# A change to a kernel

A Trainium2 kernel in raw Bass. Each change is traced through the code before it is run; then its result is given, and at the end why.

## The inputs

From the reference program:

~~~python
kernel_name = 'mk_decoder_preln_d1_seqx_r4_104d21'
~~~

The reference program's inputs, by name, type and shape:

~~~text
x: float32 [8, 512, 256]
ctx_1024: float32 [8, 512, 256]
mask_BxSxS2_ik1: int32 [8, 512, 512]
L0_attn_ln_g: float32 [256]
L0_attn_ln_b: float32 [256]
L0_attn_w_qkvb: float32 [256, 1024]
L0_attn_b_qkvb: float32 [1024]
L0_attn_w_out: float32 [256, 256]
L0_attn_b_out: float32 [256]
L0_xattn_gamma: float32 [256]
L0_xattn_beta: float32 [256]
L0_ffn_ln_g: float32 [256]
L0_ffn_ln_b: float32 [256]
L0_ffn_w1: float32 [1024, 256]
L0_ffn_w2: float32 [256, 1024]
~~~

## The kernel

This version passes the check below. Parts that the changes do not touch are left out, as marked.

~~~python
import math
from contextlib import ExitStack
import numpy as np
import concourse.bass as bass
from concourse import mybir
F32 = mybir.dt.float32
BF16 = mybir.dt.bfloat16
I32 = mybir.dt.int32
ALU = mybir.AluOpType
ACT = mybir.ActivationFunctionType
AX = mybir.AxisListType
P = 128
B, S, D = 8, 512, 256
NH, HD = 16, 16
NW = S // P
NT = B * NW
DC = D // P
FF = 1024
FC = FF // P
# ... lines 20 to 26 stand in the diff
LN_EPS = 1e-5
NORM_EPS = 1e-6
NEG = -9000000000000000.0
ROUND = 12582912.0
BITS = 31
BLOCK = (18, 17)
SAMPLES, SAMPLE, SAMPLE_EVERY = (5, 8), (48, 96), (48, 256)
# ... lines 34 to 41 left out
X_GROUPS = [(0, 2), (2, 8), (8, 14), (14, NCK)]
# ... lines 43 to 45 left out
ORDER = [(0, 0), (0, 1), (0, 2), (1, 0), (1, 1), (1, 2), (0, 3), (1, 3)] + [(b, w) for b in range(2, B) for w in range(NW)]
# ... lines 47 to 80 left out
    at = np.float32(1.0 - 0.005) * np.float32(n - 1)
# ... lines 82 to 84 left out
class Chain:
    def __init__(self, engine, sem):
        self.engine, self.sem, self.k = engine, sem, 0
    def issue(self, instruction):
        self.k += 1
        instruction.then_inc(self.sem, 1)
        return self.k
    def need(self, place):
        self.engine.wait_ge(self.sem, place)
    def __call__(self, instruction):
        self.need(self.issue(instruction))
    def restart(self):
        self.engine.sem_clear(self.sem)
        self.k = 0
def decoder(nc, x, ctx, mask, ln_g, ln_b, w_qkvb, b_qkvb, w_out, b_out, x_gamma, x_beta,
# ... lines 100 to 105 left out
    with ExitStack() as stack:
        def sb(name, shape, dt=F32):
            return stack.enter_context(nc.sbuf_tensor(name, shape, dt))
        def sem(name):
            return stack.enter_context(nc.semaphore(name))
# ... lines 111 to 132 left out
        columns = sb("columns", [P, 6 * DC])
# ... lines 134 to 141 left out
        at = [0]
# ... lines 143 to 150 left out
        after_loads = at[0]
        wraw = [arena[:, k * 2 * FF:(k + 1) * 2 * FF].rearrange("p (c n) -> p c n", c=(FC, DC)[k]) for k in range(2)]
        at[0] = after_loads
        cbuf = take(NH * 48)
        sq = take(CW)
# ... lines 156 to 161 stand in the diff
        prod = take(1024)
        PF = [PR[:, 0:1024], take(1024)]
        red = take(128)
        assert at[0] - third >= NW * (D + S)
        sexp_flat, kexp_flat, wq_flat = take(NH * P), take(NH // 2 * P), take(DC * 4 * D)
        sexp = sexp_flat.rearrange("p (h n) -> p h n", h=NH)
        kexp = kexp_flat.rearrange("p (b n) -> p b n", b=NH // 2)
# ... lines 169 to 174 left out
        for c0, m0 in ((third, third + NW * D), (betas_at, betas_at + 4 * CW + NH * P)):
# ... lines 176 to 185 left out
        at[0] = 0
# ... lines 187 to 194 left out
        at[0] = 0
        padded = take_work(9 * 2 * CW).rearrange("p (r z) -> p r z", z=2 * CW)
        kq = [padded[:, 2 * k + 1, :] for k in range(4)]
# ... lines 198 to 200 left out
        qe = take_work(2 * CW).rearrange("p (f e t) -> p f e t", f=DC, e=2)
        ust = take_work(2 * D).rearrange("p (e n) -> p e n", e=2)
# ... lines 203 to 206 left out
        at[0] = 0
# ... lines 208 to 238 left out
        two, two_g = a_few(2), a_few(2)
# ... lines 240 to 242 left out
        at[0] = 0
# ... lines 244 to 264 left out
        ps = [stack.enter_context(nc.psum_tensor(f"ps{k}", [P, 512], F32)) for k in range(4)]
# ... lines 266 to 272 left out
        (consts, dve, pool_own, tern_ready, tern_T, tern_out, abs_ready, abs_sum,
         stat_ready, biases_ready, factors_ready, rounded, bounded, x_sums) = [sem(n) for n in (
             "consts dve pool_own tern_ready tern_T tern_out abs_ready abs_sum "
             "stat_ready biases_ready factors_ready rounded bounded x_sums").split()]
        w_in, vec_in, vec_T, vec_ready, wo_in, wraw_in, const_in = (
            sem(n) for n in "w_in vec_in vec_T vec_ready wo_in wraw_in const_in".split())
        x_in = [sem(f"x_in{k}") for k in range(len(X_GROUPS))]
        xs_in = [sem(f"xs_in{k}") for k in range(4)]
        (u_done, ut_ready, far_used, pre2, prod1, prod2, sexp_dve, kt_ready, rn_ready, k_ready, c_ready, x_done) = [
            sem(n) for n in ("u_done ut_ready far_used pre2 prod1 prod2 sexp_dve kt_ready rn_ready k_ready c_ready "
                             "x_done").split()]
        (sexp_act, upd_out, ust_ready, kexp_ready, att_out, kraw_ready, oT_ready, dq_ready, beta_ready, nT_ready, qe_ready,
         xn_ready, xr_ready) = [sem(n) for n in (
             "sexp_act upd_out ust_ready kexp_ready att_out kraw_ready oT_ready dq_ready beta_ready nT_ready qe_ready "
             "xn_ready xr_ready").split()]
        (s_mm, uT_mm, g1_mm, g2_mm, ret_mm, rn_T, att_mm, k_mm, q_mm, beta_mm, n_mm, o_mm, w_mm, xn_T) = [
            sem(n) for n in ("s_mm uT_mm g1_mm g2_mm ret_mm rn_T att_mm k_mm q_mm beta_mm n_mm o_mm w_mm "
                             "xn_T").split()]
        att_masked, xb_ready, seeded, half_masked, pool_chain = (sem(n) for n in "att_masked xb_ready seeded half_masked pool_chain".split())
        ctx_in = [sem(f"ctx_in{k}") for k in range(4)]
        (ctx_T, ctxT_ready, q_ready, q_T, qT_ready, logit_mm, logit_ready, prob_ready,
         prob_T, probT_ready, pv_ready, y_ready) = [sem(n) for n in (
             "ctx_T ctxT_ready q_ready q_T qT_ready logit_mm logit_ready prob_ready "
             "prob_T probT_ready pv_ready y_ready").split()]
        (hq_ready, hq_T, hqT_ready, up_mm, act_own, gabs,
         gr_ready, gc_ready, ga_ready, gd_ready, down_mm, out_ready, stored) = [sem(n) for n in (
# ... lines 299 to 305 stand in the diff
         h_ready, h_last, habs_ready, cand_taken) = [sem(n) for n in (
             "means_known squares_known q_known yn_known hn_known hn_ready xbeta_ready y_scaled x2_ready h_scaled "
             "h_ready h_last habs_ready cand_taken").split()]
        found = sem("found")
        part = [sem(f"part{k}") for k in range(2)]
        whole = [sem(f"whole{k}") for k in range(2)]
        slow_part = [sem(f"slow_part{k}") for k in range(2)]
        slow_whole = [sem(f"slow_whole{k}") for k in range(2)]
        slow_own = [sem(f"slow_own{k}") for k in range(2)]
        scale_ready = [sem(f"scale_ready{k}") for k in range(2)]
# ... lines 316 to 319 left out
        def logit_bank(n):
            return (ps[1][:, :], psG[:, 512:1024], ps[0][:, :])[n % 3]
# ... lines 322 to 336 left out
        def load_x(engine, k, b):
            first, last = X_GROUPS[k]
            rows = x[b:b + 1, first * CT:last * CT, :].rearrange("a (n t) d -> t (a n) d", t=CT)
            engine.dma_start(xc[b * CT:(b + 1) * CT, first:last, :], rows).then_inc(x_in[k], 16)
        @block.sync
        def _(sp):
# ... lines 343 to 358 left out
            for j in range(NCK):
# ... lines 360 to 364 left out
                if j == NCK - 2:
                    sp.wait_ge(ret_mm, NCK)
                    for t, vec in ((xg_s, x_gamma), (xb_s, x_beta), (fg_s, f_g), (fb_s, f_b)):
                        sp.dma_start(t[:, :], everywhere(vec)).then_inc(const_in, 16)
                if j == NCK - 1:
                    sp.wait_ge(u_done, NCK)
                    context(2)
                sp.wait_ge(x_done, j + 1)
                for b in range(B):
                    sp.dma_start(xs[c * CT:(c + 1) * CT, w * B + b, :], xc[b * CT:(b + 1) * CT, j, :]).then_inc(xs_in[w], 16)
            sp.wait_ge(o_mm, NCK)
# ... lines 376 to 386 left out
        def _(pool):
# ... lines 388 to 390 left out
            G.memset(ones[:, :], 1.0).then_inc(consts, 1)
            pool.wait_ge(pool_own, 2)
            blocks = block16[:, :].rearrange("p (h i) -> p h i", h=NH // DC)
            G.affine_select(out=blocks, in_=blocks, compare_op=ALU.is_ge, fill=0.0, base=0,
                            pattern=[[-HD, NH // DC], [0, HD]], channel_multiplier=1).then_inc(pool_own, 1)
            pool.wait_ge(pool_own, 3)
            G.affine_select(out=blocks, in_=blocks, compare_op=ALU.is_ge, fill=0.0, base=HD - 1,
                            pattern=[[HD, NH // DC], [0, HD]], channel_multiplier=-1).then_inc(consts, 1)
            G.affine_select(out=ident[:, :], in_=ident[:, :], compare_op=ALU.not_equal, fill=1.0,
                            base=0, pattern=[[-1, P]], channel_multiplier=1).then_inc(consts, 1)
            pool.wait_ge(consts, 3)
            G.tensor_copy(ident_b[:, :], ident[:, :]).then_inc(consts, 1)
            G.memset(cbuf, 0.0).then_inc(consts, 1)
            for k in range(5):
                G.memset(padded[:, 2 * k, :], 0.0).then_inc(consts, 1)
            G.memset(kexp.rearrange("p b n -> p (b n)"), 0.0).then_inc(consts, 1)
            G.memset(sexp.rearrange("p h n -> p (h n)"), 0.0).then_inc(consts, 1)
            G.memset(ust.rearrange("p e n -> p (e n)"), 0.0).then_inc(consts, 1)
            G.memset(G3, 0.0).then_inc(consts, 1)
            pool.wait_ge(consts, 14)
# ... lines 411 to 425 stand in the diff
                ss, root, length = nrm
                own(G.tensor_scalar(length, ss, NORM_EPS * NORM_EPS, None, ALU.max))
                own(G.tensor_tensor(root, length, half, ALU.pow))
                pool.wait_ge(rn_T, m)
                G.tensor_copy(rn_wide.rearrange("p (h d) -> p h d", d=HD),
                              root.rearrange("p (h a) -> p h a", a=1).broadcast_to([P, NH, HD])).then_inc(rn_ready, 1)
            def x_added(j):
                pool.wait_ge(mixed_out, j + 1)
# ... lines 434 to 439 left out
            def row_norms(w):
                cols = slice(w * B, (w + 1) * B)
# ... lines 442 to 444 left out
                G.tensor_tensor(qs[:, cols], qs[:, cols], qr[:, cols], ALU.mult).then_inc(q_known, 1)
# ... lines 446 to 503 left out
            def roots(first, end, root, gain, floor, shift, ready):
# ... lines 505 to 507 left out
                G.tensor_tensor(shift[:, first:end], s1[:, first:end], root[:, first:end], ALU.mult).then_inc(ready, 1)
# ... lines 509 to 542 left out
        def _(act):
            A = nc.scalar
            def state(j):
                act.wait_ge(s_mm, j)
                for heads in (slice(0, NH // 2), slice(NH // 2, NH)):
                    for r in range(2, 4):
                        rows = slice(32 * r, 32 * r + 32)
                        for e in range(2):
                            cols = slice(32 * r + HD * e, 32 * r + HD * e + HD)
# ... lines 552 to 555 left out
            def updates_out(j):
                act.wait_ge(u_done, j + 1)
                act.wait_ge(uT_mm, j)
                A.activation(upd.rearrange("p (h t) -> p h t", t=CT),
                             cbuf.rearrange("p (h s) -> p h s", s=48)[:, :, 0:CT], ACT.Copy).then_inc(upd_out, 1)
            def updates_turned(j):
                act.wait_ge(uT_mm, j + 1)
                act.wait_ge(o_mm, j)
                for e in range(2):
                    last = A.activation(ust[:, e, :].rearrange("p (h e d) -> p e h d", e=2, d=HD)[:, e],
                                        update_bank(j)[:, 0:D].rearrange("p (h e d) -> p e h d", e=2, d=HD)[:, e], ACT.Copy)
                last.then_inc(ust_ready, 1)
            def keys_spread(j):
                act.wait_ge(kt_ready, j + 1)
                act.wait_ge(s_mm, j)
                for r in range(4):
                    rows = slice(32 * r, 32 * r + 32)
# ... lines 573 to 583 stand in the diff
                for f in range(DC):
                    A.activation(kq[m % 4][:, f * P:(f + 1) * P], ps[1][:, f * P:(f + 1) * P], ACT.Identity,
                                 bias=bcol[:, DC + f:DC + f + 1])
                    last = A.activation(sq[:, f * P:(f + 1) * P], ps[1][:, f * P:(f + 1) * P], ACT.Square,
                                        bias=bcol[:, DC + f:DC + f + 1])
                last.then_inc(kraw_ready, 1)
            def key_sums_out(m):
                act.wait_ge(n_mm, m + 1)
                act.wait_ge(rn_ready, m)
                A.activation(nrm[0], ps[1][:, 0:NH], ACT.Copy, scale=-1.0).then_inc(seeded, 1)
            def key_copied_out(m):
                act.wait_ge(k_ready, m + 1)
                A.activation(ps[1][:, CW:2 * CW], kq[m % 4][:, 0:CW], ACT.Copy).then_inc(key_copied, 1)
            def mixed_copied(j):
                act.wait_ge(w_mm, j + 1)
                act.wait_ge(x_done, j)
                A.activation(mixed_s, ps[2][:, 0:D], ACT.Copy).then_inc(mixed_out, 1)
            def outputs_turned(j):
                act.wait_ge(o_mm, j + 1)
                act.wait_ge(w_mm, j)
                A.activation(oT.rearrange("p (h t) -> p h t", t=CT),
                             psR[j % 2][:, :].rearrange("p (h k t) -> p h k t", k=2, t=CT)[:, :, 1], ACT.Copy, scale=-1.0).then_inc(oT_ready, 1)
            def queries(m):
                act.wait_ge(q_mm, m + 1)
                for f in range(DC):
                    last = A.activation(kq[m % 4][:, CW + f * P:CW + (f + 1) * P], ps[2][:, f * P:(f + 1) * P], ACT.Identity,
                                        bias=bcol[:, f:f + 1])
                last.then_inc(dq_ready, 1)
            def betas(m):
                act.wait_ge(beta_mm, m + 1)
                for f in range(DC):
                    last = A.activation(beta[m % 4][:, f * P:(f + 1) * P], ps[0][:, f * P:(f + 1) * P], ACT.Sigmoid,
                                        bias=bcol[:, 3 * DC + f:3 * DC + f + 1])
                last.then_inc(beta_ready, 1)
            def scaled_by_feature(m):
                act.wait_ge(xn_T, m + 1)
                for c in range(DC):
                    last = A.activation(nT[m % 4][:, c, :], ps[0][:, c * P:(c + 1) * P], ACT.Identity,
# ... lines 622 to 628 stand in the diff
                                        ACT.Copy, scale=nparity[:, e:e + 1])
                last.then_inc(qe_ready, 1)
            def normed_x(i):
                act.wait_ge(stat_ready, [a <= i < b for a, b in STAT_GROUPS].index(True) + 1)
                if i >= 2:
# ... lines 634 to 641 left out
            def input_sums(k):
                first = 8 + 3 * k
# ... lines 644 to 651 left out
            def input_squares(k):
                first = 8 + 3 * k
# ... lines 654 to 684 left out
            def weights_turned(q):
                act.wait_ge(tern_T, q + 1)
                if q < 2:
                    A.activation(w1t[:, q, :], ps[q][:, :].bitcast(BF16), ACT.Copy).then_inc(tern_out, 1)
                else:
                    A.activation(flat(w2t[:, 4 * (q - 2):4 * (q - 2) + 4, :]), psT[q - 2].bitcast(BF16), ACT.Copy).then_inc(tern_out, 1)
            def row_sums(i):
# ... lines 692 to 695 left out
                A.activation(scrap[i % 2], xs[:, i, :], ACT.Copy, accum_out=s1[:, i:i + 1]).then_inc(act_own, 1)
            def row_means(w):
                act.wait_ge(act_own, (w + 1) * B)
                A.activation(qs[:, w * B:(w + 1) * B], s1[:, w * B:(w + 1) * B], ACT.Copy, scale=-1.0 / D).then_inc(means_known, 1)
# ... lines 700 to 727 left out
            def context_whole(b, c):
                act.wait_ge(ctx_T, DC * b + c + 1)
                A.activation(ctxT[b][:, c, :], context_bank(b, c), ACT.Copy).then_inc(ctxT_ready, 1)
            def context_piece(b, p):
# ... lines 732 to 734 left out
                A.activation(ctxT[b % 2][:, p // 2, p % 2 * D:p % 2 * D + D], piece_bank, ACT.Copy).then_inc(ctxT_ready, 1)
# ... lines 736 to 753 left out
            def query_turned(n):
# ... lines 755 to 757 left out
                A.activation(flat(nT[n % 2][:, :, :]), query_bank(n), ACT.Copy, scale=-1.0 / math.sqrt(D)).then_inc(qT_ready, 1)
# ... lines 759 to 764 left out
            def probabilities_turned(n):
# ... lines 766 to 768 left out
                A.activation(probT[n % 2], ps[prob_bank(n)][:, :], ACT.Copy).then_inc(probT_ready, 1)
# ... lines 770 to 790 left out
            def exists(i):
                return 0 <= i < NCK
# ... lines 793 to 797 left out
            act.wait_ge(consts, 1)
# ... lines 799 to 817 left out
            act.wait_ge(consts, CONSTS)
            early_tiles = iter(range(2 * B))
            for j in range(NCK + 1):
# ... lines 821 to 835 left out
                if j >= 1 and exists(j + 2):
                    key_sums_out(j + 2)
                if j == NCK:
# ... lines 839 to 842 left out
                if exists(j):
                    early_work(j)
                    early_stats(j)
                    for _ in range(QUERIES_AT.get(j, 0)):
                        early_query(next(early_tiles))
                    attention_out(j, 0)
                    attention_out(j, 1)
                if exists(m + 2):
# ... lines 851 to 858 stand in the diff
                    queries(m)
                    if j == 0:
                        input_sums(0)
                    if j < MOMENT_SLOTS:
                        input_squares(j)
                    betas(m)
                    keys(m)
                if m == NCK:
                    act.wait_ge(squares_known, 3 * B)
                    A.activation(scrap[0][:, 0:1], ones[:, 0:1], ACT.Exp)
                if exists(j - 1):
                    mixed_copied(j - 1)
                if j == NCK - 1:
# ... lines 872 to 906 left out
            def quantised(i):
# ... lines 908 to 910 left out
                A.activation(hq[i % 2][:, :], absb[i % 2][:, :], ACT.Copy, bias=-ROUND).then_inc(hq_ready, 1)
            def turned(i):
# ... lines 913 to 915 left out
                A.activation(hqT[i % 2][:, :], psT[i % 2].bitcast(BF16), ACT.Copy).then_inc(hqT_ready, 1)
            def gelu(i, f):
                n = i * FC + f
                act.wait_ge(up_mm, n + 1)
                A.activation(gT[:, n * 512:(n + 1) * 512], ps[n % 3][:, :], ACT.Gelu, scale=deq[:, 0:1]).then_inc(gabs, 1)
# ... lines 921 to 953 left out
        def _(v):
# ... lines 955 to 1029 left out
            def solve(j, between):
# ... lines 1031 to 1034 left out
                for t in range(1, CT):
# ... lines 1036 to 1042 left out
                    elif t % 4 == 2:
                        a = t // 4
                        part = prod[:, 0:NH * 8].rearrange("p (h t s) -> p h t s", t=2, s=4)
# ... lines 1046 to 1054 left out
                    else:
                        n, a = (8, 0) if t == 8 else (4, t // 8)
                        src = far if n == 8 else g2h[:, :, a].rearrange("p h (t s) -> p h t s", s=4)
                        part = prod[:, 0:NH * n * n].rearrange("p (h t s) -> p h t s", t=n, s=n)
# ... lines 1059 to 1073 left out
            def keys_normed(m):
                v.wait_ge(rn_T, m + 1)
                if m >= 2:
                    v.wait_ge(kraw_ready, min(m + 2, NCK))
# ... lines 1078 to 1112 left out
            def far_products(m):
                v.wait_ge(k_ready, m + 1)
                if m >= 2:
                    v.wait_ge(g1_mm, 2 * (m - 1))
                    v.wait_ge(key_copied, m - 1)
# ... lines 1118 to 1120 left out
            def near_products(m):
                v.wait_ge(g2_mm, m)
                v.wait_ge(k_ready, m + 1)
                if m >= 2:
                    v.wait_ge(key_copied, m - 1)
# ... lines 1126 to 1131 left out
            def state(j):
                v.wait_ge(s_mm, j)
                v.wait_ge(ret_mm, j)
                for heads in (slice(0, NH // 2), slice(NH // 2, NH)):
                    for r in range(2):
                        rows = slice(32 * r, 32 * r + 32)
# ... lines 1138 to 1142 left out
            def keys_turned(m):
                v.wait_ge(kexp_ready, m)
                V.transpose(kt, kq[m % 4][:, 0:CW]).then_inc(kt_ready, 1)
# ... lines 1146 to 1215 left out
            def exists(i):
                return 0 <= i < NCK
# ... lines 1218 to 1227 left out
            V.tensor_copy(columns[:, :], ps[2][:, 0:6 * DC]).then_inc(vec_ready, 1)
            v.wait_ge(vec_ready, 1)
            v.wait_ge(consts, CONSTS)
# ... lines 1231 to 1339 left out
            def narrowed(k, n_cand, hi, lo):
                values, n_kept = cand[:, 0:n_cand], n_cand // KEPT * 8
                c_f = c_i[:, :].bitcast(F32)
                for s in range(SAMPLES[k]):
                    first = s * SAMPLE_EVERY[k]
                    done = own.issue(V.max(ranks[:, 8 * s:8 * s + 8], cand[:, first:first + SAMPLE[k]]))
                own.need(done)
                V.tensor_reduce(acc2[:, 0:1], ranks[:, 0:8 * SAMPLES[k]].rearrange("p (s e) -> p s e", e=8)[:, :, 7:8],
                                AX.XY, ALU.add).then_inc(part[k], 1)
# ... lines 1349 to 1360 left out
                for e in range(EDGES):
                    V.tensor_scalar(edge_marks[:, e * n_cand:(e + 1) * n_cand], values, edge[:, e:e + 1], None,
                                    ALU.is_ge, ALU.add, accum_out=counts[:, e:e + 1]).then_inc(part[k], 1)
# ... lines 1364 to 1383 left out
                for r in range(ROUNDS[k]):
# ... lines 1385 to 1387 left out
                    for e in range(3):
                        V.tensor_scalar(marks[e][:, 0:n_kept], kept_k, trial[r % 2][:, e:e + 1], None, ALU.is_ge, ALU.add,
                                        accum_out=shares[:, e:e + 1]).then_inc(part[k], 1)
# ... lines 1391 to 1419 left out
            def in_last_block(k, kept_k):
                n_kept = kept_k.shape[1]
                V.tensor_scalar(marks[0][:, 0:n_kept], kept_k, upper, None, ALU.is_ge, ALU.add,
                                accum_out=shares[:, 0:1]).then_inc(part[k], 1)
                own(V.scalar_tensor_tensor(cand2[:, 0:n_kept], kept_k, upper, kept_k, ALU.is_lt, ALU.mult))
                own(V.max(tops, cand2[:, 0:n_kept]))
                V.tensor_tensor(top2[:, 1:2], top2[:, 1:2], tops[:, 2:3], ALU.max).then_inc(part[k], 1)
# ... lines 1427 to 1432 left out
                V.tensor_reduce(row3[0:1, 0:2], at_place, AX.X, ALU.max).then_inc(part[k], 1)
# ... lines 1434 to 1436 left out
            def at_found(k, kept_k, hi, lo):
                n_kept = kept_k.shape[1]
                V.tensor_scalar(marks[0][:, 0:n_kept], kept_k, two[:, 0:1], None, ALU.is_ge, ALU.add,
                                accum_out=shares[:, 0:1]).then_inc(part[k], 1)
                own(V.scalar_tensor_tensor(cand2[:, 0:n_kept], kept_k, two[:, 0:1], kept_k, ALU.is_lt, ALU.mult))
                V.tensor_reduce(tops[:, 0:1], cand2[:, 0:n_kept], AX.X, ALU.max).then_inc(part[k], 1)
                v.wait_ge(whole[k], 3 + ROUNDS[k])
                own.issue(V.tensor_scalar(keep_i, psX[:, 3 * P:3 * P + 1], float(hi - lo), wanted, ALU.add, ALU.is_ge))
                V.tensor_reduce(row3[0:1, 0:2], psX[0:1, 0:2 * P].rearrange("p (a n) -> p a n", a=2), AX.X,
                                ALU.max).then_inc(part[k], 1)
# ... lines 1447 to 1454 left out
            def quantile(k, src, per_part, n_cand, negative_reach):
# ... lines 1456 to 1462 left out
                V.scalar_tensor_tensor(flag2[:, k:k + 1], lowv[:, :], negative_reach, flag[:, k:k + 1],
                                       ALU.is_le, ALU.max).then_inc(part[k], 1)
                v.wait_ge(part[k], EDGES + 3 * ROUNDS[k] + 5)
# ... lines 1466 to 1544 left out
        def _(pe):
            M = nc.tensor
            def ternary_sums():
                pe.wait_ge(abs_ready, 8)
                pe.wait_ge(far_used, 12)
                M.matmul(psG[:, 896:904], ones[:, :], wabs[:, :], start=True, stop=True).then_inc(abs_sum, 1)
            def weights_turned(q):
                if q == 0:
                    pe.wait_ge(tern_ready, 8)
                for r in range(8):
                    if q < 2:
                        bank, block = ps[q][:, :], w1q[:, r, q * P:(q + 1) * P]
                    else:
                        bank, block = psT[q - 2], w2q[:, r % 2, (4 * (q - 2) + r // 2) * P:(4 * (q - 2) + r // 2 + 1) * P]
                    last = M.transpose(bank.bitcast(BF16)[:, r * P:(r + 1) * P], block, ident_b[:, :])
                last.then_inc(tern_T, 1)
            def state(j):
                pe.wait_ge(kexp_ready, j + 1)
                for b in range(NH // 2):
                    if b % 4 == 0:
                        pe.wait_ge(ut_ready, 2 * j + 1 + b // 4)
                    last = M.matmul(psS[:, b * 64:b * 64 + 64], kexp[:, b, :], utm[:, b * 64:b * 64 + 64],
                                    start=j == 0 and b == 0, stop=True, skip_group_check=True)
# ... lines 1568 to 1574 stand in the diff
                last.then_inc(uT_mm, 1)
            def near_gram(m):
                pe.wait_ge(prod2, m + 1)
                if m >= 1:
                    pe.wait_ge(far_used, m)
                M.matmul(psG[:, 0:512], block16[:, :], PR[:, 1024:1536], start=True, stop=True)
                M.matmul(psG[:, 512:896], block16[:, :], PR[:, 1536:1920], start=True, stop=True).then_inc(g2_mm, 1)
            def far_gram(m, f):
                pe.wait_ge(prod1, m + 1)
                pe.wait_ge(pre2, m + 1)
                M.matmul(psG[:, f * 512:(f + 1) * 512], block16[:, :], PF[m % 2][:, f * 512:(f + 1) * 512],
                         start=True, stop=True).then_inc(g1_mm, 1)
            def retrieval(m):
                pe.wait_ge(k_ready, m + 1)
                pe.wait_ge(dq_ready, m + 1)
                first = 2 * (m % 4)
                rows = padded[:, first:first + 3, :].rearrange("p z (k h t) -> p h z k t", k=2, t=CT)
                into = psR[m % 2][:, :].rearrange("p (h k t) -> p h k t", k=2, t=CT)
                for h in range(NH):
                    if h % (NH // 2) == 0:
                        pe.wait_ge(sexp_dve, 2 * m - 1 + h // (NH // 2))
                        pe.wait_ge(sexp_act, 2 * m - 1 + h // (NH // 2))
                    a, b = 1 if h == 0 else 0, 2 if h == NH - 1 else 3
                    last = M.matmul(into[:, h - 1 + a:h - 1 + b], sexp[:, h, :], rows[:, h, a:b],
                                    start=False, stop=True, skip_group_check=True)
                last.then_inc(ret_mm, 1)
            def norms_turned(m):
                pe.wait_ge(rn_ready, m + 1)
                pe.wait_ge(k_ready, m)
                if m == 14:
                    pe.wait_ge(factors_ready, 1)
# ... lines 1606 to 1623 stand in the diff
                    first = s * D + f * P
                    for c in range(DC):
                        last = M.matmul(out[:, f * P:(f + 1) * P], wq_s[:, c, first:first + P], nT[m % 4][:, c, :],
                                        start=c == 0, stop=c == DC - 1)
                last.then_inc(sem, 1)
            def queries(m):
                pe.wait_ge(dq_ready, m)
                pe.wait_ge(nT_ready, m + 1)
                project(ps[2], m, 0, q_mm)
            def betas(m):
                project(ps[0], m, 3, beta_mm)
            def keys(m):
                pe.wait_ge(seeded, m)
                project(ps[1], m, 1, k_mm)
            def values(m):
                into = psR[m % 2][:, :].rearrange("p (f b k t) -> p f k b t", f=DC, k=2, t=CT)
                for f in range(DC):
                    first = 2 * D + f * P
                    for c in range(DC):
                        last = M.matmul(into[:, f, 0], wq_s[:, c, first:first + P], nT[m % 4][:, c, :].rearrange("p (b t) -> p b t", t=CT),
                                        start=f == 0 and c == 0, stop=c == DC - 1, skip_group_check=True)
                if m == 0:
                    last.then_inc(ret_mm, 1)
            def key_sums(m):
                pe.wait_ge(kraw_ready, m + 1)
                pick = block16[:, :].rearrange("p (h d) -> p h d", d=HD)[:, :, 0]
# ... lines 1650 to 1673 stand in the diff
                    last = M.matmul(ps[2][:, 0:D], oT[:, c * P:(c + 1) * P], wo_s[:, c, :], start=c == 0, stop=c == DC - 1)
                last.then_inc(w_mm, 1)
            def turn(m):
                pe.wait_ge(xn_ready, m + 1)
                pe.wait_ge(beta_ready, m)
                for c in range(DC):
                    last = M.transpose(ps[0][:, c * P:(c + 1) * P], xn[m % 2][:, c * P:(c + 1) * P], ident[:, :])
                last.then_inc(xn_T, 1)
            def context_whole(b, c):
                pe.wait_ge(ctx_in[b], 32)
                if b == 0:
                    pe.wait_ge(far_used, NCK)
                else:
                    pe.wait_ge(mixed_out, NCK - 1)
                for u in range(NW):
                    last = M.transpose(context_bank(b, c)[:, u * P:(u + 1) * P], ctx_s[b][:, u, c * P:(c + 1) * P], ident[:, :])
# ... lines 1690 to 1697 left out
            def query(n):
                if n in EARLY:
                    pe.wait_ge(q_early, len(EARLY))
                    rows = y[:, ORDER[n][1] * B + ORDER[n][0], :]
                else:
                    k = LATE.index(n)
                    pe.wait_ge(q_ready, k + 1)
                    rows = xn[k % 2][:, :]
# ... lines 1706 to 1710 left out
            def logits(n):
# ... lines 1712 to 1714 left out
                if n == 0:
                    pe.wait_ge(k_ready, NCK)
                elif n == 2:
                    pe.wait_ge(ust_ready, NCK)
# ... lines 1719 to 1723 left out
            def probabilities(n):
                pe.wait_ge(prob_ready, n + 1)
                if n == 1:
                    pe.wait_ge(mixed_out, NCK)
# ... lines 1728 to 1744 left out
            def exists(i):
                return 0 <= i < NCK
            pe.wait_ge(consts, 1)
            for _ in range(30):
                M.matmul(psX[:, 0:P], ones[:, :], ones[:, :], start=True, stop=True)
            pe.wait_ge(consts, 4)
            pe.wait_ge(vec_in, 48)
            M.transpose(ps[2][:, 0:6 * DC], vector_rows, ident[0:6 * DC, 0:6 * DC]).then_inc(vec_T, 1)
# ... lines 1753 to 1773 left out
            pe.wait_ge(consts, CONSTS)
            pe.wait_ge(wo_in, 32)
            for j in range(NCK + 1):
# ... lines 1777 to 1782 left out
                if j >= 2 and exists(j):
# ... lines 1784 to 1786 left out
                if exists(j - 1):
                    updates_turned(j - 1)
                if j >= 1 and exists(j):
                    retrieval(j)
                if j >= 1 and exists(j + 2):
                    pe.wait_ge(prod2, j + 2)
                    key_sums(j + 2)
                if j == NCK:
                    logits(1)
                    query(2)
                    context_whole(1, 0)
# ... lines 1798 to 1829 stand in the diff
                    if j == 0:
                        values(1)
                    keys(m)
                if exists(j - 1):
                    mixed(j - 1, m)
                if j == NCK - 1:
# ... lines 1836 to 1855 left out
            def combine(part_s, whole_s):
                with pe.Fori(0, BITS + 1) as r:
                    pe.wait_ge(part_s, r + 1)
                    M.matmul(psX[:, 0:1], ones[:, :], acc2[:, 0:1], start=True, stop=True).then_inc(whole_s, 1)
# ... lines 1860 to 1864 left out
                M.matmul(psX[:, 0:2], ones[0:1, :], row2b[0:1, :], start=True, stop=True).then_inc(whole_s, 1)
            def quantile(k):
                pe.wait_ge(part[k], 1)
                M.matmul(psX[:, 0:1], ones[:, :], acc2[:, 0:1], start=True, stop=True).then_inc(whole[k], 1)
                pe.wait_ge(part[k], 1 + EDGES)
                M.matmul(psX[:, 0:EDGES], ones[:, :], counts, start=True, stop=True).then_inc(whole[k], 1)
                for r in range(ROUNDS[k]):
                    pe.wait_ge(part[k], 4 + EDGES + 3 * r)
                    M.matmul(psX[:, 0:3], ones_b, shares[:, 0:3], start=True, stop=True).then_inc(whole[k], 1)
                pe.wait_ge(part[k], 3 + EDGES + 3 * ROUNDS[k])
# ... lines 1875 to 1880 left out
                pe.wait_ge(part[k], 4 + EDGES + 3 * ROUNDS[k])
                M.matmul(psX[:, 0:len(columns)], ones[0:1, :], row3[0:1, 0:len(columns)], start=True, stop=True).then_inc(whole[k], 1)
                pe.wait_ge(part[k], EDGES + 3 * ROUNDS[k] + 5)
# ... lines 1884 to 1907 left out
            def up_by_token(i, f):
# ... lines 1909 to 1911 left out
                for c in range(DC):
                    first = c * 512 + r * P
# ... lines 1914 to 1931 left out
            for n in range(NT):
# ... lines 1933 to 1937 left out
                for f in range(FC):
                    first = f * 512 + r * P
# ... lines 1940 to 1957 left out
~~~

## The check

Each version is built for the chip and then run in the instruction-level simulator with its race detector on. The run must end, and the outputs must be finite and agree with the reference within bounds. A version can fail by a data race, a semaphore race, a deadlock, NaN or inf, wrong values, a read of memory that it has not written, or a refusal by the build. The simulator fills memory that was never written with NaN and refuses most reads of bytes that still belong to an earlier tile. The race detector takes semaphore waits and drains, with what follows from them, as order. Queue order serves between TensorE's matmuls and transposes, except in the row-tile case below; on another engine it does not order a compute instruction's write after an earlier compute instruction's read, whatever the distance. It also counts as data races, when nothing orders them, two engines on one PSUM bank and 32-partition quadrant, reads included; two matmuls from different row tiles of one tiling mode into one bank and quadrant; and two Pool instructions in which different Q7 cores both read or both write the same 16 partitions, the cores being counted from each operand's start partition. A wait on an engine's compute instruction covers its earlier compute instructions. Most reads of SBUF or PSUM bytes last written under another tensor's name are refused, padding included.

## Change 1, to the kernel above

~~~diff
--- before.py
+++ after.py
@@ -20,7 +20,8 @@
 CT = 16
 NCK = S // CT
 CW = NH * CT
-CONSTS = 16
+HALF = P // 2
+CONSTS = 17
 SEED = float(0x5F3759DF)
 SEG = 128
 H_SEG = 256
@@ -156,6 +157,8 @@
         betas_at = at[0]
         beta = [take(CW) for _ in range(4)]
         attn = [take(NH * P) for _ in range(2)]
+        same_half = attn[0][:, NH * HALF:NH * HALF + HALF]
+        all_pairs = attn[1][:, NH * HALF:NH * HALF + P]
         PR = take(1920)
         third = at[0]
         G2, G3, G4 = take(512), take(512), take(128)
@@ -299,7 +302,7 @@
              "hq_ready hq_T hqT_ready up_mm act_own gabs "
              "gr_ready gc_ready ga_ready gd_ready down_mm out_ready stored").split()]
         yn_ready, hr_ready, hs_ready, tok_mm, picked, cand_ready = [sem(n) for n in "yn_ready hr_ready hs_ready tok_mm picked cand_ready".split()]
-        mixed_out, key_copied = sem("mixed_out"), sem("key_copied")
+        mixed_out, key_copied, first_out = sem("mixed_out"), sem("key_copied"), sem("first_out")
         last_known, q_early, att_moments, hid_moments, last_moments, xbeta_late = [
             sem(n) for n in "last_known q_early att_moments hid_moments last_moments xbeta_late".split()]
         (means_known, squares_known, q_known, yn_known, hn_known, hn_ready, xbeta_ready, y_scaled, x2_ready, h_scaled,
@@ -411,15 +414,25 @@
             g3 = G3.rearrange("p (q t s) -> p q t s", t=2, s=4)
             for t in range(2):
                 G.memset(g3[:, :, t, 2 + t], 1.0).then_inc(consts, 1)
+            G.memset(all_pairs, 1.0).then_inc(half_masked, 1)
+            pool.wait_ge(half_masked, 1)
+            G.affine_select(out=all_pairs, in_=all_pairs, compare_op=ALU.is_ge, fill=0.0, base=0,
+                            pattern=[[1, P]], channel_multiplier=-1).then_inc(half_masked, 1)
+            pool.wait_ge(half_masked, 2)
+            blocks = all_pairs.rearrange("p (b t) -> p b t", t=CT)
+            G.affine_select(out=blocks, in_=blocks, compare_op=ALU.is_ge, fill=0.0, base=0,
+                            pattern=[[-CT, B], [0, CT]], channel_multiplier=1).then_inc(half_masked, 1)
+            pool.wait_ge(half_masked, 3)
+            for u in range(2):
+                rows = slice(HALF * u, HALF * u + HALF)
+                G.tensor_copy(same_half[rows, :], all_pairs[rows, HALF * u:HALF * u + HALF]).then_inc(half_masked, 1)
+            pool.wait_ge(half_masked, 5)
+            G.memset(all_pairs, 0.0).then_inc(consts, 1)
             def mask_attention(j):
-                pool.wait_ge(att_out, 4 * (j + 1))
-                keys = attn[j % 2].rearrange("p (h t) -> p h t", h=NH)
-                G.affine_select(out=keys, in_=keys, compare_op=ALU.is_ge, fill=0.0, base=0,
-                                pattern=[[0, NH], [1, P]], channel_multiplier=-1).then_inc(half_masked, 1)
-                pool.wait_ge(half_masked, j + 1)
-                pairs = attn[j % 2].rearrange("p (h b t) -> p h b t", h=NH, t=CT)
-                G.affine_select(out=pairs, in_=pairs, compare_op=ALU.is_ge, fill=0.0, base=0,
-                                pattern=[[0, NH], [-CT, B], [0, CT]], channel_multiplier=1).then_inc(att_masked, 1)
+                pool.wait_ge(att_out, 2 * (j + 1))
+                keys = attn[j % 2][:, 0:NH * HALF].rearrange("p (h t) -> p h t", h=NH)
+                G.tensor_tensor(keys, keys, same_half.rearrange("p (a t) -> p a t", a=1).broadcast_to([P, NH, HALF]),
+                                ALU.mult).then_inc(att_masked, 1)
             own = Chain(pool, pool_chain)
             def key_norms(m):
                 pool.wait_ge(seeded, m + 1)
@@ -573,11 +586,11 @@
                     last = A.activation(kexp[rows, :, 32 * r:32 * r + 32],
                                         kt[rows, :].rearrange("p (b n) -> p b n", n=32), ACT.Copy)
                 last.then_inc(kexp_ready, 1)
-            def attention_out(j, r):
-                act.wait_ge(att_mm, 4 * j + r + 1)
-                if r == 0 and j >= 1:
+            def attention_out(j, f):
+                act.wait_ge(att_mm, 2 * j + 2)
+                if f == 0 and j >= 1:
                     act.wait_ge(o_mm, j - 1)
-                A.activation(attn[j % 2][:, r * 512:(r + 1) * 512], ps[(2, 0)[r % 2]][:, :], ACT.Copy).then_inc(att_out, 1)
+                A.activation(attn[j % 2][:, f * 512:(f + 1) * 512], ps[(2, 0)[f]][:, :], ACT.Copy).then_inc(att_out, 1)
             def keys(m):
                 act.wait_ge(k_mm, m + 1)
                 act.wait_ge(n_mm, m)
@@ -622,7 +635,7 @@
                                         bias=lnb_s[:, c:c + 1], scale=lng_s[:, c:c + 1])
                 last.then_inc(nT_ready, 1)
             def queries_by_parity(j):
-                act.wait_ge(att_mm, 4 * j)
+                act.wait_ge(att_mm, 2 * j)
                 act.wait_ge(dq_ready, j + 1)
                 for e in range(2):
                     last = A.activation(qe[:, :, e, :], kq[j % 4][:, CW:2 * CW].rearrange("p (f t) -> p f t", f=DC),
@@ -851,8 +864,6 @@
                     normed_x(m + 2)
                 if exists(j):
                     residual(j)
-                    attention_out(j, 2)
-                    attention_out(j, 3)
                 if exists(j - 1):
                     outputs_turned(j - 1)
                 if exists(m):
@@ -1568,7 +1579,7 @@
                 last.then_inc(s_mm, 1)
             def updates_turned(j):
                 pe.wait_ge(upd_out, j + 1)
-                pe.wait_ge(att_out, 4 * (j + 1))
+                pe.wait_ge(att_out, 2 * (j + 1))
                 pe.wait_ge(mixed_out, j)
                 for f in range(DC):
                     last = M.transpose(update_bank(j)[:, f * P:(f + 1) * P], upd[:, f * P:(f + 1) * P], ident[:, :])
@@ -1606,18 +1617,22 @@
                 for f in range(DC):
                     last = M.transpose(turned_norms_bank(m)[:, f * P:(f + 1) * P], rn_wide[:, f * P:(f + 1) * P], ident[:, :])
                 last.then_inc(rn_T, 1)
-            def attention(j, r):
-                if r == 0:
+            def attention(j, part):
+                if part == 0:
                     pe.wait_ge(qe_ready, j + 1)
                     pe.wait_ge(ust_ready, j)
-                elif r == 1:
                     pe.wait_ge(nT_ready, min(j + 4, NCK))
                 else:
-                    pe.wait_ge(att_out, 4 * j + r - 1)
-                rows = slice(32 * r, 32 * r + 32)
+                    pe.wait_ge(att_mm, 2 * j + 1)
                 for f in range(DC):
-                    last = M.matmul(ps[(2, 0)[r % 2]][:, f * 2 * P:(f + 1) * 2 * P], kq[j % 4][rows, f * P:(f + 1) * P],
-                                    qe[rows, f].rearrange("p e t -> p (e t)"), start=True, stop=True)
+                    for u in range(2):
+                        tokens = slice(HALF * u, HALF * u + HALF)
+                        for r in (2 * part, 2 * part + 1):
+                            rows = slice(32 * r, 32 * r + 32)
+                            first = part * 2 * P + f * P
+                            last = M.matmul(ps[(2, 0)[r % 2]][tokens, first:first + P].rearrange("p (e t) -> p e t", e=2),
+                                            kq[j % 4][rows, f * P + HALF * u:f * P + HALF * u + HALF],
+                                            qe[rows, f, :, tokens], start=True, stop=True)
                 last.then_inc(att_mm, 1)
             def project(out, m, s, sem):
                 for f in range(DC):
@@ -1650,24 +1665,28 @@
                 for f in range(DC):
                     last = M.matmul(ps[1][:, f * B:(f + 1) * B], sq[:, f * P:(f + 1) * P], pick, start=True, stop=True)
                 last.then_inc(n_mm, 1)
-            def outputs(j):
-                pe.wait_ge(ust_ready, j + 1)
-                pe.wait_ge(att_masked, j + 1)
+            def outputs(j, u):
+                if u == 0:
+                    pe.wait_ge(ust_ready, j + 1)
+                    pe.wait_ge(att_masked, j + 1)
+                else:
+                    pe.wait_ge(first_out, j + 1)
                 into = psR[j % 2][:, :].rearrange("p (f b k t) -> p f k b t", f=DC, k=2, t=CT)
+                rows = slice(HALF * u, HALF * u + HALF)
                 for f in range(DC):
                     for e in range(2):
                         for r in range(4):
-                            at_ = r * 512 + (2 * f + e) * P
+                            at_ = r % 2 * 512 + r // 2 * 2 * P + f * P + e * HALF
                             cols = slice(f * P + 32 * r, f * P + 32 * r + 32)
-                            last = M.matmul(into[32 * r:32 * r + 32, f, 1], ust[:, e, cols],
-                                            attn[j % 2][:, at_:at_ + P].rearrange("p (b t) -> p b t", t=CT),
+                            last = M.matmul(into[32 * r:32 * r + 32, f, 1, 4 * u:4 * u + 4], ust[rows, e, cols],
+                                            attn[j % 2][rows, at_:at_ + HALF].rearrange("p (b t) -> p b t", t=CT),
                                             start=False, stop=True, skip_group_check=True)
-                last.then_inc(o_mm, 1)
+                last.then_inc((first_out, o_mm)[u], 1)
             def mixed(j, m):
                 if m < NCK:
                     pe.wait_ge(dq_ready, m + 1)
                 else:
-                    pe.wait_ge(att_out, min(4 * (j + 2), 4 * NCK))
+                    pe.wait_ge(att_out, min(2 * (j + 2), 2 * NCK))
                 pe.wait_ge(oT_ready, j + 1)
                 pe.wait_ge(mixed_out, j)
                 for c in range(DC):
@@ -1798,32 +1817,31 @@
                     context_whole(1, 1)
                     pe.wait_ge(ctxT_ready, 4)
                 if exists(j):
+                    attention(j, 0)
                     far_gram(j, 0)
                     far_gram(j, 1)
-                    attention(j, 0)
                     attention(j, 1)
                 if exists(j - 1):
-                    outputs(j - 1)
-                if exists(j):
-                    attention(j, 2)
-                    attention(j, 3)
+                    outputs(j - 1, 0)
                 if exists(j + 2) and j >= 1:
                     norms_turned(j + 2)
+                if exists(j - 1):
+                    outputs(j - 1, 1)
                 if exists(m):
-                    pe.wait_ge(att_out, 4 * j + 3)
+                    pe.wait_ge(att_out, 2 * j + 1)
                     queries(m)
                     if j == 0:
                         norms_turned(2)
-                    pe.wait_ge(att_out, 4 * j + 4)
+                    pe.wait_ge(att_out, 2 * j + 2)
                 elif exists(j + 1):
-                    pe.wait_ge(att_out, 4 * j + 3)
+                    pe.wait_ge(att_out, 2 * j + 1)
                     kept_busy(ps[2], 4)
                 if j == 11:
                     ternary_sums()
                 if exists(j + 1):
                     near_gram(j + 1)
                 if j < NCK <= m:
-                    pe.wait_ge(att_out, 4 * j + 4)
+                    pe.wait_ge(att_out, 2 * j + 2)
                     kept_busy(ps[0], 7)
                 if exists(m):
                     betas(m)
~~~

### Trace

1. The hunks in order.
- Constants: `HALF = 64`; `CONSTS` 16 to 17.
- Arena: `same_half` is `attn[0][:, 1024:1088]`, `all_pairs` is `attn[1][:, 1024:1152]`.
- New semaphore `first_out`.
- Pool: builds the mask, counting on `half_masked` to 5, one more `consts` increment; `mask_attention` becomes one multiply over columns 0:1024, waiting `att_out >= 2(j+1)`.
- ScalarE `attention_out`: two copies per chunk from `ps[2]`, `ps[0]`, both after `att_mm >= 2j+2`.
- `queries_by_parity` waits `att_mm >= 2j`; `attention_out(j, 2)` and `(j, 3)` leave the loop.
- TensorE `updates_turned` and `mixed`: `att_out` counts halve.
- `attention(j, part)`: 32x64 tiles into `ps[2]`, `ps[0]`.
- `outputs(j, u)`: 64x32 tiles into `psR[j % 2]`.
- TensorE loop: reordered, counts halved.

2. `consts`. Printed increments: ones 1, block16 2, ident 3, ident_b 4, cbuf 5, five padded 10, kexp 11, sexp 12, ust 13, G3 14, two g3 memsets 16. This matches the old 16; the final memset gives 17. Other engines wait for 1, 4 and 17. All increments come from Pool in one order, and each `half_masked` wait (1, 2, 3, 5) equals everything issued so far, so no value is ambiguous.

3. Mask values and cores. The first select keeps t - p >= 0, the second keeps p - 16b >= 0. Together: p <= t inside one block of 16. The copies take `all_pairs[0:64, 0:64]` and `all_pairs[64:128, 64:128]`, the two diagonal halves. Do the two unseparated copies clash over Q7 cores? The u=0 copy reads and writes partitions 0-63, the u=1 copy 64-127: no shared 16 partitions. Counted from partition 64, the u=1 copy uses cores 0-3, where the full-height select used cores 4-7; `wait_ge(half_masked, 3)` separates those. The memset follows `wait_ge(half_masked, 5)`, and all later Pool work is issued after that wait.

4. Are the mask bytes free? They are slices of the arena, so one tensor name. `wraw`'s slices are `arena[:, 0:2048]` and `[2048:4096]`. The value of `after_loads` and the `wraw` loads are left out. In the loop, ScalarE now writes `attn` columns 0:1024 only, so 1024:1088 survives as the mask. `mask_attention` reads `same_half` behind the wait for 5.

5. `attention`, operands. Stationary `kq[rows, ...]` is 32 x 64 at partition 32r; moving `qe[rows, f, :, tokens]` is 32 x 2 x 64; the output has 64 partitions from 64u and 128 columns. `first` = 256·part + 128f: part 0 gives 0, 128; part 1 gives 256, 384, ending at 512. Row and column positions follow operand starts at multiples of 32, as the Trainium skill, "TensorE: Matmul & The Clock Gate", requires. Every matmul has `start=True`, which clears bits and leaves data, and nothing accumulates. Both banks are fully written.

6. Row tiles on one bank. The Trainium skill, "PSUM — Partial Sum Buffer", states that different row tiles of one tiling mode writing one bank and quadrant at the same time collide. In part 0, r=0 goes to `ps[2]` and r=1 to `ps[0]`. Part 1 puts r=2 into `ps[2]` and r=3 into `ps[0]`, a different row tile; `pe.wait_ge(att_mm, 2 * j + 1)` waits for the last matmul of part 0. Chunk j+1 part 0 waits `qe_ready >= j+2`, raised after ScalarE waited `att_mm >= 2(j+1)`. Both directions are ordered.

7. Other users of `ps[2]` and `ps[0]` before part 0. The old r=0 waits and the old r=1 wait `nT_ready >= min(j + 4, NCK)` now all precede part 0, a superset for each bank. Can the earlier position deadlock? `nT_ready` needs `xn_T` from `turn`, whose call is not among the printed lines after `attention(j, 0)`, so it does not lie between old and new positions; only `far_gram` was passed. In ScalarE's printed loop `key_sums_out`, `early_work` and `early_stats` precede `attention_out`; the call sites of `queries_by_parity` and `scaled_by_feature` are left out. `far_gram` now stands before part 1, as it stood before r=0, so `attention_out` depends on nothing new.

8. `att_mm` and `att_out` by hand. j=0: `att_mm` 1, 2; ScalarE waits 2, `att_out` 1 (`ps[2]`), 2 (`ps[0]`). j=15: 31, 32; j=31: 63, 64. `queries(m)` writes `ps[2]` after `att_out >= 2j+1`; `betas(m)` writes `ps[0]` after `2j+2`. `mixed` for m >= 32 waits at most 64, which is reached. ScalarE cannot run a chunk ahead ambiguously, since one engine raises each count in order. The removed blocks carried waits on `att_mm` only, now covered by `2j+2`. `attn[j % 2]` is overwritten after `o_mm >= j-1`, raised by `outputs(j-2, 1)`, which covers u=0.

9. `outputs` indices. `at_` for r=3, f=1, e=1 is 512+256+128+64 = 960, ending at 1024. Bank r%2 lands at 512·(r%2), part r//2 at 256, f at 128, e at 64: the layout of step 5. Rows 64u.. hold keys of batches 4u..4u+3, and the output slice `4u:4u+4` holds the same batches; the dropped cross-half blocks were masked to zero before. Accumulation stays `start=False` on the same elements, two addends (e) each.

10. `outputs` row tiles on `psR`. u=0 uses row tile 0, u=1 row tile 64, same bank and quadrants. `pe.wait_ge(first_out, j + 1)` orders them: j=0 waits 1, j=31 waits 32. Across chunks, `outputs(j+2, 0)` reuses the banks after `att_masked >= j+3`, which follows `att_out`, which follows ScalarE's wait `o_mm >= j+1`, the end of `outputs(j, 1)`. `retrieval` and `values` use full-height operands, a different tiling, in queue order.

11. `norms_turned(j+2)` moves before `outputs(j-1, 1)`, so `o_mm = j` now comes after waits on `rn_ready >= j+3`, `k_ready >= j+2` and, at m=14, `factors_ready`. Does any depend on `o_mm >= j`? `rn_ready` comes from Pool `key_norms` after `seeded`, from `key_sums_out(j+2)`, which precedes `outputs_turned(j-1)` in ScalarE's order. ScalarE `updates_turned(j-1)` waits only `o_mm >= j-1`. In the old order `norms_turned` also followed `attention(j, 2)` and `(j, 3)`, hence `att_out >= 4j+2`; that guarantee is gone. `turned_norms_bank` is left out, so a clash with `ps[2]` or `ps[0]` cannot be shown. The VectorE loop order is left out too.

12. Weighing. Counts, shapes and mask values agree, and each row-tile pair has its wait. The riskiest new access is row tile 64 writing `psR` beside row tile 0, closed by `pe.wait_ge(first_out, j + 1)`; next is r=2 on `ps[2]`, closed by the `att_mm` wait. Residual risk lies in the bank of `norms_turned` and in early writes to the arena. The printed lines point to a pass.

Verdict before the run: it passes the check (chance of passing: 66 in 100).

### Result

The version passed the check. It also gave the right result on a Trainium2 chip.

## Why change 1 passed

A near version failed with a data race:

~~~text
PsumBankConflict: PSUM bank conflict (core 0): PE WRITE(ps2) and the earlier PE WRITE(ps2) both use PSUM bank 2, partitions 0-31, and nothing orders them: the earlier instruction is PE instruction #94 and engine PE is only synchronized with PE instructions through #91. PSUM collision: two Tensor Engine matmuls from different row tiles (stationary operands at SBUF partitions 0 and 32, tiling mode 32x64) write the same PSUM bank quadrant (partitions 0-63 and 0-63) without ordering. The PE array runs different row tiles of one tiling mode concurrently; on trn2 this is NRT error 1004 (PSUM_COLLISION) at 4 or more fp32 columns per matmul and silently wrong sums at 1-2 columns.
[cut]
~~~

From that version to this one (the hunks that bear on the fault; 2 others are left out):

~~~diff
--- before.py
+++ after.py
@@ -588,5 +588,5 @@
                 last.then_inc(kexp_ready, 1)
             def attention_out(j, f):
-                act.wait_ge(att_mm, 2 * j + f + 1)
+                act.wait_ge(att_mm, 2 * j + 2)
                 if f == 0 and j >= 1:
                     act.wait_ge(o_mm, j - 1)
@@ -1618,17 +1618,20 @@
                     last = M.transpose(turned_norms_bank(m)[:, f * P:(f + 1) * P], rn_wide[:, f * P:(f + 1) * P], ident[:, :])
                 last.then_inc(rn_T, 1)
-            def attention(j, f):
-                if f == 0:
+            def attention(j, part):
+                if part == 0:
                     pe.wait_ge(qe_ready, j + 1)
                     pe.wait_ge(ust_ready, j)
+                    pe.wait_ge(nT_ready, min(j + 4, NCK))
                 else:
-                    pe.wait_ge(nT_ready, min(j + 4, NCK))
-                for u in range(2):
-                    tokens = slice(HALF * u, HALF * u + HALF)
-                    for r in range(4):
-                        rows = slice(32 * r, 32 * r + 32)
-                        last = M.matmul(ps[(2, 0)[f]][tokens, r * P:(r + 1) * P].rearrange("p (e t) -> p e t", e=2),
-                                        kq[j % 4][rows, f * P + HALF * u:f * P + HALF * u + HALF],
-                                        qe[rows, f, :, tokens], start=True, stop=True)
+                    pe.wait_ge(att_mm, 2 * j + 1)
+                for f in range(DC):
+                    for u in range(2):
+                        tokens = slice(HALF * u, HALF * u + HALF)
+                        for r in (2 * part, 2 * part + 1):
+                            rows = slice(32 * r, 32 * r + 32)
+                            first = part * 2 * P + f * P
+                            last = M.matmul(ps[(2, 0)[r % 2]][tokens, first:first + P].rearrange("p (e t) -> p e t", e=2),
+                                            kq[j % 4][rows, f * P + HALF * u:f * P + HALF * u + HALF],
+                                            qe[rows, f, :, tokens], start=True, stop=True)
                 last.then_inc(att_mm, 1)
             def project(out, m, s, sem):
@@ -1663,19 +1666,21 @@
                     last = M.matmul(ps[1][:, f * B:(f + 1) * B], sq[:, f * P:(f + 1) * P], pick, start=True, stop=True)
                 last.then_inc(n_mm, 1)
-            def outputs(j):
-                pe.wait_ge(ust_ready, j + 1)
-                pe.wait_ge(att_masked, j + 1)
+            def outputs(j, u):
+                if u == 0:
+                    pe.wait_ge(ust_ready, j + 1)
+                    pe.wait_ge(att_masked, j + 1)
+                else:
+                    pe.wait_ge(first_out, j + 1)
                 into = psR[j % 2][:, :].rearrange("p (f b k t) -> p f k b t", f=DC, k=2, t=CT)
+                rows = slice(HALF * u, HALF * u + HALF)
                 for f in range(DC):
                     for e in range(2):
-                        for u in range(2):
-                            rows = slice(HALF * u, HALF * u + HALF)
-                            for r in range(4):
-                                at_ = f * 512 + r * P + e * HALF
-                                cols = slice(f * P + 32 * r, f * P + 32 * r + 32)
-                                last = M.matmul(into[32 * r:32 * r + 32, f, 1, 4 * u:4 * u + 4], ust[rows, e, cols],
-                                                attn[j % 2][rows, at_:at_ + HALF].rearrange("p (b t) -> p b t", t=CT),
-                                                start=False, stop=True, skip_group_check=True)
-                last.then_inc(o_mm, 1)
+                        for r in range(4):
+                            at_ = r % 2 * 512 + r // 2 * 2 * P + f * P + e * HALF
+                            cols = slice(f * P + 32 * r, f * P + 32 * r + 32)
+                            last = M.matmul(into[32 * r:32 * r + 32, f, 1, 4 * u:4 * u + 4], ust[rows, e, cols],
+                                            attn[j % 2][rows, at_:at_ + HALF].rearrange("p (b t) -> p b t", t=CT),
+                                            start=False, stop=True, skip_group_check=True)
+                last.then_inc((first_out, o_mm)[u], 1)
             def mixed(j, m):
                 if m < NCK:
~~~

The weak place is TensorE writing one PSUM bank from different row tiles. The message states the rule: matmuls from different row tiles of one tiling mode run concurrently and collide on a bank and quadrant. The Trainium skill, "PSUM — Partial Sum Buffer", agrees.

In the near version the bank was `ps[(2, 0)[f]]` with `for r in range(4)` inside, so r=0 and r=1 both wrote `ps[2]`, partitions 0-63, back to back. That matches the message: bank 2, stationary operands at partitions 0 and 32, mode 32x64.

This version picks `ps[(2, 0)[r % 2]]` with `r in (2 * part, 2 * part + 1)`, so each part gives a bank one row tile. `pe.wait_ge(att_mm, 2 * j + 1)` holds r=2 and r=3 until r=0 and r=1 finish. The next chunk's part 0 waits on `qe_ready`, raised after `act.wait_ge(att_mm, 2 * j)`. Both parts write both banks, so `attention_out` waits for `2 * j + 2`.

The kernel before the change also shared each bank between two row tiles; `pe.wait_ge(att_out, 4 * j + r - 1)` ordered them.

The near `outputs` interleaved u=0 and u=1 on `psR`, likely the same collision (not reached in its run). `pe.wait_ge(first_out, j + 1)` closes it here.

The trace in hindsight. The forecast was right. Step 6 decided it, with step 10 closing the same hazard on `psR`. Step 12 ranked `psR` above `ps[2]`; the near run stopped on `ps[2]` first.

Step 11's `att_out >= 4j+2` stands: the old wait `4 * j + r - 1` gives `4 * j + 2` at r=3.

Steps 4, 7 and 11 rested on left-out lines: `after_loads` and the `wraw` loads, the call sites of `turn`, `queries_by_parity` and `scaled_by_feature`, and `turned_norms_bank`. The pass settles these for this check: no race on the mask bytes or the norms bank, and no deadlock from the reordering.

To carry over. When a change retiles matmuls onto partial-height stationary operands, list for each PSUM bank and quadrant which row tiles write it. Each pair of different row tiles of one tiling mode that would write one bank and quadrant needs separate banks or quadrants, or a wait or an explicit drain that covers the earlier matmul, within a chunk and across chunks.
